# Sharing the last tile's pair evacuation out of PSUM among three engines, with a new semaphore for the third

A Trainium2 kernel in raw Bass, reviewed for correctness before it was run.

## The reference

~~~python
import numpy as np
import jax
import jax.numpy as jnp
def _softmax(x, axis=-1):
    return jax.nn.softmax(x, axis=axis)
def _gelu(x):
    return jax.nn.gelu(x, approximate=True)
def _silu(x):
    return jax.nn.silu(x)
def _sigmoid(x):
    return jax.nn.sigmoid(x)
def _layernorm(x, axis=-1, eps=1e-05):
    m = jnp.mean(x, axis=axis, keepdims=True)
    v = jnp.var(x, axis=axis, keepdims=True)
    return (x - m) / jnp.sqrt(v + eps)
def _scatter_add(tgt, idx, src, axis=0):
    return tgt.at[idx].add(src)
def _segment_sum(src, seg, n):
    return jax.ops.segment_sum(src, seg, n)
kernel_name = 'mk_dlrm_tower_d1_rec_r8_cc8c44'
def setup_inputs(seed: int=0):
    np.random.seed(seed)
    _w = jnp.asarray
    def _rec_inputs():
        import jax
        import jax.numpy as jnp
        _tk = jax.random.key(seed)
        dense_ctx = jax.random.normal(jax.random.fold_in(_tk, 190), (512, 16), jnp.float32)
        ids = jnp.stack([jax.random.randint(jax.random.fold_in(_tk, 200 + f), (512,), 0, v, jnp.int32) for f, v in enumerate([125000, 12500, 12500, 1250, 1000, 1250, 1000, 1000, 1000, 1250, 1250, 1000, 1000, 1250, 1250, 1000, 1250, 12500, 1250, 1250, 1000, 1000, 1250, 12500, 12500, 12500, 12500])], axis=1)
        tbl_0 = 0.05 * jax.random.normal(jax.random.fold_in(_tk, 500 + 0), (125000, 128), jnp.float32)
        tbl_1 = 0.05 * jax.random.normal(jax.random.fold_in(_tk, 500 + 1), (12500, 128), jnp.float32)
        tbl_2 = 0.05 * jax.random.normal(jax.random.fold_in(_tk, 500 + 2), (12500, 128), jnp.float32)
        tbl_3 = 0.05 * jax.random.normal(jax.random.fold_in(_tk, 500 + 3), (1250, 128), jnp.float32)
        tbl_4 = 0.05 * jax.random.normal(jax.random.fold_in(_tk, 500 + 4), (1000, 128), jnp.float32)
        tbl_5 = 0.05 * jax.random.normal(jax.random.fold_in(_tk, 500 + 5), (1250, 128), jnp.float32)
        tbl_6 = 0.05 * jax.random.normal(jax.random.fold_in(_tk, 500 + 6), (1000, 128), jnp.float32)
        tbl_7 = 0.05 * jax.random.normal(jax.random.fold_in(_tk, 500 + 7), (1000, 128), jnp.float32)
        tbl_8 = 0.05 * jax.random.normal(jax.random.fold_in(_tk, 500 + 8), (1000, 128), jnp.float32)
        tbl_9 = 0.05 * jax.random.normal(jax.random.fold_in(_tk, 500 + 9), (1250, 128), jnp.float32)
        tbl_10 = 0.05 * jax.random.normal(jax.random.fold_in(_tk, 500 + 10), (1250, 128), jnp.float32)
        tbl_11 = 0.05 * jax.random.normal(jax.random.fold_in(_tk, 500 + 11), (1000, 128), jnp.float32)
        tbl_12 = 0.05 * jax.random.normal(jax.random.fold_in(_tk, 500 + 12), (1000, 128), jnp.float32)
        tbl_13 = 0.05 * jax.random.normal(jax.random.fold_in(_tk, 500 + 13), (1250, 128), jnp.float32)
        tbl_14 = 0.05 * jax.random.normal(jax.random.fold_in(_tk, 500 + 14), (1250, 128), jnp.float32)
        tbl_15 = 0.05 * jax.random.normal(jax.random.fold_in(_tk, 500 + 15), (1000, 128), jnp.float32)
        tbl_16 = 0.05 * jax.random.normal(jax.random.fold_in(_tk, 500 + 16), (1250, 128), jnp.float32)
        tbl_17 = 0.05 * jax.random.normal(jax.random.fold_in(_tk, 500 + 17), (12500, 128), jnp.float32)
        tbl_18 = 0.05 * jax.random.normal(jax.random.fold_in(_tk, 500 + 18), (1250, 128), jnp.float32)
        tbl_19 = 0.05 * jax.random.normal(jax.random.fold_in(_tk, 500 + 19), (1250, 128), jnp.float32)
        tbl_20 = 0.05 * jax.random.normal(jax.random.fold_in(_tk, 500 + 20), (1000, 128), jnp.float32)
        tbl_21 = 0.05 * jax.random.normal(jax.random.fold_in(_tk, 500 + 21), (1000, 128), jnp.float32)
        tbl_22 = 0.05 * jax.random.normal(jax.random.fold_in(_tk, 500 + 22), (1250, 128), jnp.float32)
        tbl_23 = 0.05 * jax.random.normal(jax.random.fold_in(_tk, 500 + 23), (12500, 128), jnp.float32)
        tbl_24 = 0.05 * jax.random.normal(jax.random.fold_in(_tk, 500 + 24), (12500, 128), jnp.float32)
        tbl_25 = 0.05 * jax.random.normal(jax.random.fold_in(_tk, 500 + 25), (12500, 128), jnp.float32)
        tbl_26 = 0.05 * jax.random.normal(jax.random.fold_in(_tk, 500 + 26), (12500, 128), jnp.float32)
        _rk = jax.random.fold_in(_tk, 7)
        W_top1 = 0.0521996 * jax.random.normal(jax.random.fold_in(_tk, 801), (367, 512), jnp.float32)
        W_top2 = 0.0441942 * jax.random.normal(jax.random.fold_in(_tk, 802), (512, 256), jnp.float32)
        W_top3 = 0.0625 * jax.random.normal(jax.random.fold_in(_tk, 803), (256, 1), jnp.float32)
        b_top1 = jnp.zeros((512,), jnp.float32)
        b_top2 = jnp.zeros((256,), jnp.float32)
        return (dense_ctx, ids, tbl_0, tbl_1, tbl_2, tbl_3, tbl_4, tbl_5, tbl_6, tbl_7, tbl_8, tbl_9, tbl_10, tbl_11, tbl_12, tbl_13, tbl_14, tbl_15, tbl_16, tbl_17, tbl_18, tbl_19, tbl_20, tbl_21, tbl_22, tbl_23, tbl_24, tbl_25, tbl_26, W_top1, b_top1, W_top2, b_top2, W_top3)
    dense_ctx, ids, tbl_0, tbl_1, tbl_2, tbl_3, tbl_4, tbl_5, tbl_6, tbl_7, tbl_8, tbl_9, tbl_10, tbl_11, tbl_12, tbl_13, tbl_14, tbl_15, tbl_16, tbl_17, tbl_18, tbl_19, tbl_20, tbl_21, tbl_22, tbl_23, tbl_24, tbl_25, tbl_26, W_top1, b_top1, W_top2, b_top2, W_top3 = _rec_inputs()
    def _L0_rec_setup():
        import jax, jax.numpy as jnp
        import numpy as np
        def _tri_indices(num_feas):
            return np.array([i * num_feas + j for j in range(1, num_feas) for i in range(j)], dtype=np.int32)
        key = jax.random.key(seed)
        batch, num_feas, embed_dim = (2048, 27, 128)
        inputs = jax.random.normal(key, (batch, num_feas, embed_dim), dtype=jnp.float32)
        return {'inputs': inputs, 'num_feas': num_feas}
    _L0_rec_all = _L0_rec_setup()
    _L0_rec_in = {k: v for k, v in _L0_rec_all.items() if k in ()}
    del _L0_rec_all
    return {'dense_ctx': dense_ctx, 'ids': ids, 'tbl_0': tbl_0, 'tbl_1': tbl_1, 'tbl_2': tbl_2, 'tbl_3': tbl_3, 'tbl_4': tbl_4, 'tbl_5': tbl_5, 'tbl_6': tbl_6, 'tbl_7': tbl_7, 'tbl_8': tbl_8, 'tbl_9': tbl_9, 'tbl_10': tbl_10, 'tbl_11': tbl_11, 'tbl_12': tbl_12, 'tbl_13': tbl_13, 'tbl_14': tbl_14, 'tbl_15': tbl_15, 'tbl_16': tbl_16, 'tbl_17': tbl_17, 'tbl_18': tbl_18, 'tbl_19': tbl_19, 'tbl_20': tbl_20, 'tbl_21': tbl_21, 'tbl_22': tbl_22, 'tbl_23': tbl_23, 'tbl_24': tbl_24, 'tbl_25': tbl_25, 'tbl_26': tbl_26, 'W_top1': W_top1, 'b_top1': b_top1, 'W_top2': W_top2, 'b_top2': b_top2, 'W_top3': W_top3}
def reference(dense_ctx, ids, tbl_0, tbl_1, tbl_2, tbl_3, tbl_4, tbl_5, tbl_6, tbl_7, tbl_8, tbl_9, tbl_10, tbl_11, tbl_12, tbl_13, tbl_14, tbl_15, tbl_16, tbl_17, tbl_18, tbl_19, tbl_20, tbl_21, tbl_22, tbl_23, tbl_24, tbl_25, tbl_26, W_top1, b_top1, W_top2, b_top2, W_top3):
    import jax
    import jax.numpy as jnp
    def _L0_rec_ref(inputs, num_feas):
        import jax, jax.numpy as jnp
        import numpy as np
        def _tri_indices(num_feas):
            return np.array([i * num_feas + j for j in range(1, num_feas) for i in range(j)], dtype=np.int32)
        dot = jnp.einsum('bnd,bmd->bnm', inputs, inputs)
        idx = jnp.asarray(_tri_indices(num_feas))
        flat = dot.reshape(inputs.shape[0], num_feas * num_feas)
        return flat[:, idx]
    e = jnp.stack([tbl_0[ids[:, 0]], tbl_1[ids[:, 1]], tbl_2[ids[:, 2]], tbl_3[ids[:, 3]], tbl_4[ids[:, 4]], tbl_5[ids[:, 5]], tbl_6[ids[:, 6]], tbl_7[ids[:, 7]], tbl_8[ids[:, 8]], tbl_9[ids[:, 9]], tbl_10[ids[:, 10]], tbl_11[ids[:, 11]], tbl_12[ids[:, 12]], tbl_13[ids[:, 13]], tbl_14[ids[:, 14]], tbl_15[ids[:, 15]], tbl_16[ids[:, 16]], tbl_17[ids[:, 17]], tbl_18[ids[:, 18]], tbl_19[ids[:, 19]], tbl_20[ids[:, 20]], tbl_21[ids[:, 21]], tbl_22[ids[:, 22]], tbl_23[ids[:, 23]], tbl_24[ids[:, 24]], tbl_25[ids[:, 25]], tbl_26[ids[:, 26]]], axis=1)
    z = _L0_rec_ref(e, 27)
    z = z.reshape(z.shape[0], -1)
    h = jnp.concatenate([z, dense_ctx], axis=1)
    h = jnp.maximum(h @ W_top1 + b_top1, 0.0)
    h = jnp.maximum(h @ W_top2 + b_top2, 0.0)
    y = h @ W_top3
    return y
_drawn_inputs = setup_inputs
def setup_inputs(seed=0):
    import zlib
    import numpy as np
    out = dict(_drawn_inputs(seed))
    spreads = {'b_top1': (0.0, 0.1), 'b_top2': (0.0, 0.1)}
    factors = {}
    for name, (base, spread) in spreads.items():
        noise = np.random.default_rng([zlib.crc32(name.encode()), seed]).standard_normal(out[name].shape)
        drawn = base * np.exp(spread * noise) if base else spread * noise
        out[name] = jnp.asarray(drawn.astype(out[name].dtype))
    for name, factor in factors.items():
        out[name] = (out[name] * factor).astype(out[name].dtype)
    return out
~~~

## The kernel before

This version passed the check below.

~~~python
from contextlib import ExitStack
import numpy as np
import concourse.bass as bass
from concourse import mybir
F32 = mybir.dt.float32
F32R = mybir.dt.float32r
I32 = mybir.dt.int32
ALU = mybir.AluOpType
ACT = mybir.ActivationFunctionType
P = 128
QUAD = 32
QUADS = P // QUAD
LOOKED_UP_TABLES = [4, 6, 3, 7, 8, 5, 11, 12, 15, 20, 21]
PLACES = [f for f in range(27) if f not in LOOKED_UP_TABLES] + LOOKED_UP_TABLES
LOOKED_UP = [*range(27 - len(LOOKED_UP_TABLES), 27)]
ROWS_K = 125
def runs(features):
    out = []
    for n, f in enumerate(features):
        if out and out[-1][1] + out[-1][2] == f:
            out[-1][2] += 1
        else:
            out.append([n, f, 1])
    return out
SLOTS = 7
MOVED_SLOTS = 3
K_SLOTS = SLOTS - MOVED_SLOTS
SHORT = QUADS * MOVED_SLOTS - 2
GAP = QUAD - SHORT
def laid_w1(W1, pair_rows):
    n_out, CTX_ROWS = W1.shape[1], (W1.shape[0] - len(pair_rows)) // 2
    laid = np.zeros((P, K_SLOTS, n_out), W1.dtype)
    row = 0
    for j in range(1, len(PLACES)):
        a, q = divmod(j + 1, QUADS)
        at = QUAD * q + (GAP if a < MOVED_SLOTS else 0)
        laid[at:at + j, a if a < MOVED_SLOTS else a - MOVED_SLOTS] = W1[pair_rows[row:row + j]]
        row += j
    for q in range(2):
        laid[QUAD * q + GAP:QUAD * q + GAP + CTX_ROWS, 0] = W1[row:row + CTX_ROWS]
        row += CTX_ROWS
    return laid.reshape(P, -1)
def build_tower(nc, ids, ids_looked_up, dense_ctx_t, tables, W1, b1, W2, b2, W3, out):
    batch, FEATS = ids.shape
    D = tables[0].shape[1]
    TILES = batch // P
    CTX = dense_ctx_t.shape[0]
    H1, H2 = W2.shape
    H1C, H2C = H1 // P, H2 // P
    assert SLOTS == (FEATS - 1 + 1) // QUADS + 1
    UNMOVED = K_SLOTS - 1
    assert QUADS * 2 * MOVED_SLOTS - 2 <= GAP
    FIRST_SLOT = [1, 1, 0, 0]
    CTX_ROWS = CTX // 2
    assert CTX_ROWS <= SHORT
    gathered_features = [f for f in range(FEATS) if f not in LOOKED_UP]
    FGROUPS = [gathered_features[n:n + 4] for n in range(0, len(gathered_features), 4)]
    NFG = len(FGROUPS)
    def group(t, g):
        return FGROUPS[g]
    def rows_gathered(t, g):
        return 16 * sum(len(group(i, g)) for i in range(t + 1))
    NK = len(LOOKED_UP)
    assert NFG == 4
    CHS = [tables[f].shape[0] // ROWS_K for f in LOOKED_UP]
    SIZES = sorted(set(CHS))
    SPRAY = 120
    EMB_RING = 3
    RING = 3
    EARLY = 2
    WARM = 5
    DVE_CHS = [ch - 1 for ch in CHS]
    SG = QUADS
    UNITG = 8
    UNITS = P // (SG * UNITG)
    WIDTH = SG * (FEATS - 1)
    ROWS = QUAD * (SG - 1) + FEATS - 1
    with ExitStack() as ctx:
        def sb(name, shape, dt=F32):
            return ctx.enter_context(nc.sbuf_tensor(name, shape, dt))
        def pb(name, shape):
            return ctx.enter_context(nc.psum_tensor(name, shape, F32))
        def sem(name):
            return ctx.enter_context(nc.semaphore(name))
        ids_sb = sb("ids_sb", [P, TILES, FEATS], I32)
        emb = sb("emb", [P, EMB_RING, sum(map(len, FGROUPS)), D])
        embT = sb("embT", [P, TILES, P, QUAD])
        table = sb("table", [P, RING, SIZES[-1], D])
        id_rows_r = sb("id_rows_r", [P, batch], F32R)
        pick = sb("pick", [P, NK, P], F32R)
        idrel = sb("idrel", [P, 2, batch])
        hi = sb("hi", [P, 2, SIZES[-1], D], F32R)
        lo = sb("lo", [P, 2, SIZES[-1], D], F32R)
        onehot = sb("onehot", [P, 2, SIZES[-1] * batch], F32R)
        base_i = sb("base_i", [P, 2], I32)
        base_f = sb("base_f", [P, 2])
        pairs = sb("pairs", [P, 2, SLOTS, P])
        w1_sb = sb("w1_sb", [P, K_SLOTS, H1])
        w2_sb = sb("w2_sb", [P, H1C, H2])
        w3_sb = sb("w3_sb", [P, H2C])
        b1_sb = sb("b1_sb", [P, H1C])
        b2_sb = sb("b2_sb", [P, H2C])
        h1T = sb("h1T", [P, 2, H1C, P])
        h2T = sb("h2T", [P, 2, H2C, P])
        y_sb = sb("y_sb", [P, TILES])
        ident = sb("ident", [P, P])
        blank = sb("blank", [P, P])
        warm = sb("warm", [P, 1])
        chunk = sb("chunk", [P, 2])
        near = sb("near", [P, batch])
        id_rows = near[:, :].bitcast(I32)
        tr_ps = pb("tr_ps", [P, 2, 4, P])
        gram_ps = pb("gram_ps", [P, 2, UNITG, P])
        acc = pb("acc", [P, 2, 4 * P])
        ids_loaded = sem("ids_loaded")
        first_part_loaded = sem("first_part_loaded")
        table_loaded = [sem(f"table_loaded{r}") for r in range(RING)]
        gathered = [sem(f"gathered{g}") for g in range(NFG)]
        pads_zeroed = sem("pads_zeroed")
        blank_ready = sem("blank_ready")
        ident_zero = sem("ident_zero")
        ident_ready = sem("ident_ready")
        base_i_ready = sem("base_i_ready")
        base_f_ready = sem("base_f_ready")
        idrel_ready = sem("idrel_ready")
        near_ready = sem("near_ready")
        chunk_ready = sem("chunk_ready")
        weights_loaded = sem("weights_loaded")
        w1_loaded = sem("w1_loaded")
        onehot_by_dve = sem("onehot_by_dve")
        onehot_by_act = sem("onehot_by_act")
        id_rows_loaded = sem("id_rows_loaded")
        id_rows_zeroed = sem("id_rows_zeroed")
        id_rows_ready = sem("id_rows_ready")
        pick_ready = sem("pick_ready")
        ids_spread = sem("ids_spread")
        hi_ready = sem("hi_ready")
        lo_ready = sem("lo_ready")
        looked_up = sem("looked_up")
        vectors_out = sem("vectors_out")
        transposed = sem("transposed")
        embT_by = [sem("embT_by_dve"), sem("embT_by_act")]
        gram_done = sem("gram_done")
        pairs_by_dve = sem("pairs_by_dve")
        pairs_by_act = sem("pairs_by_act")
        rows_moved = [sem("rows_moved0"), sem("rows_moved1")]
        pairs_zeroed = sem("pairs_zeroed")
        ctx_loaded = sem("ctx_loaded")
        h1_done = sem("h1_done")
        relu1_by_act = sem("relu1_by_act")
        relu1_by_dve = sem("relu1_by_dve")
        h2_done = sem("h2_done")
        relu2_by_act = sem("relu2_by_act")
        relu2_by_dve = sem("relu2_by_dve")
        y_done = sem("y_done")
        y_copied = sem("y_copied")
        stored = sem("stored")
        ORDER = [(t, g) for t in range(TILES) for g in range(NFG)]
        AT_LOOKUP = {2: ORDER[0], 3: ORDER[1], 4: ORDER[2], 5: ORDER[3], 6: ORDER[4], 8: ORDER[5], 9: ORDER[6], 10: ORDER[7]}
        def tr(t, groups):
            return [("transposes", t, g) for g in groups if (t, g) in ORDER[len(AT_LOOKUP):]]
        STEPS = tr(0, range(NFG)) + tr(1, range(NFG)) + [("gram", 0, n) for n in range(UNITS)]
        for t in range(1, TILES - 1):
            STEPS += [("gram", t, 0), ("gram", t, 1)] + tr(t + 1, [0]) + [("gram", t, 2), ("h1", t - 1, None)]
            STEPS += tr(t + 1, [1]) + [("h2", t - 1, None)]
            STEPS += [("gram half 0", t, 3)] + tr(t + 1, [2]) + [("y", t - 1, None)]
            STEPS += tr(t + 1, [3]) + [("gram half 1", t, 3)]
        t = TILES - 1
        STEPS += [("gram", t, u) for u in range(UNITS)]
        STEPS += [("h1", t - 1, None), ("h1 unmoved slot", t, None), ("h2", t - 1, None), ("h1", t, None),
                  ("y", t - 1, None), ("h2", t, None), ("y", t, None)]
        MOVES = QUADS
        def parts(k):
            return [slice(0, CHS[k] // 2), slice(CHS[k] // 2, CHS[k])] if k < EARLY else [slice(0, CHS[k])]
        def parts_to(k):
            return k + min(k, EARLY)
        def one_hot(k, c):
            return onehot[0:ROWS_K, k % 2, batch * c:batch * (c + 1)]
        def spread_ps(k):
            return gram_ps[:, k % 2, 0:4, :].rearrange("p u c -> p (u c)")[:, 0:batch]
        def own(k):
            n = SIZES.index(CHS[k])
            return slice(n, n + 1)
        def tr_index(t, g):
            return t * NFG + g
        LAST = TILES - 1
        def h1_ps(t, n):
            return acc[:, n // 2, P * (n % 2):P * (n % 2 + 1)] if t < LAST else gram_ps[:, n // 2, 4 * (n % 2), :]
        def h2_ps(t, m):
            return tr_ps[:, m, 0, :] if t == LAST - 1 else acc[:, m, 2 * P:3 * P]
        def y_ps(t):
            return acc[:, 0, 3 * P + t:3 * P + t + 1] if t < LAST - 1 else gram_ps[:, 0, 0, t:t + 1]
        def h1_read(t, n):
            return H1C * t + (n + 1 if t == LAST else 2 * (n // 2 + 1))
        block = ctx.enter_context(nc.Block())
        @block.sync
        def _(sp):
            def load_table(k):
                f, r = LOOKED_UP[k], k % RING
                if k >= RING:
                    sp.wait_ge(lo_ready, parts_to(k - RING + 1))
                src = tables[f].rearrange("(p c) d -> p c d", c=CHS[k])
                for n, c in enumerate(parts(k) if k == 0 else [slice(0, CHS[k])]):
                    landed = first_part_loaded if k == 0 and n == 0 else table_loaded[r]
                    sp.dma_start(table[0:SPRAY, r, c, :], src[0:SPRAY, c, :]).then_inc(landed, 16)
                    sp.dma_start(table[SPRAY:ROWS_K, r, c, :], src[SPRAY:, c, :]).then_inc(landed, 16)
            sp.dma_start(ids_sb[:, :, :], ids.rearrange("(p t) f -> p t f", t=TILES)).then_inc(ids_loaded, 16)
            for k in range(RING):
                load_table(k)
            def load_context(t):
                for q in range(2):
                    sp.dma_start(pairs[QUAD * q:QUAD * q + CTX_ROWS, t % 2, 0, :],
                                 dense_ctx_t[CTX_ROWS * q:CTX_ROWS * (q + 1), t, :]).then_inc(ctx_loaded, 16)
            sp.dma_start(b1_sb[:, :], b1).then_inc(weights_loaded, 16)
            sp.dma_start(b2_sb[:, :], b2).then_inc(weights_loaded, 16)
            sp.dma_start(w3_sb[:, :], W3).then_inc(weights_loaded, 16)
            for k in range(RING, NK):
                load_table(k)
            sp.dma_start(w1_sb[:, :, :], W1.rearrange("p (a n) -> p a n", a=K_SLOTS)).then_inc(w1_loaded, 16)
            sp.dma_start(w2_sb[:, :, :], W2.rearrange("(c k) n -> k c n", k=P)).then_inc(weights_loaded, 16)
            sp.wait_ge(pairs_zeroed, 1)
            load_context(0)
            load_context(1)
            for t in range(TILES):
                sp.wait_ge(pairs_by_dve, UNITS * (t + 1))
                sp.wait_ge(pairs_by_act, UNITS * (t + 1))
                sp.wait_ge(ctx_loaded, 16 * 2 * min(t + 2, TILES))
                for q in range(QUADS):
                    sp.dma_start(pairs[QUAD * q + GAP:QUAD * (q + 1), t % 2, MOVED_SLOTS:2 * MOVED_SLOTS, :],
                                 pairs[QUAD * q:QUAD * q + SHORT, t % 2, 0:MOVED_SLOTS, :]).then_inc(rows_moved[t % 2], 16)
                if t + 2 < TILES:
                    sp.wait_ge(rows_moved[t % 2], 16 * MOVES * (t // 2 + 1))
                    load_context(t + 2)
            sp.wait_ge(y_copied, 2)
            sp.dma_start(out.rearrange("(p t) o -> p (t o)", t=TILES), y_sb[:, :]).then_inc(stored, 16)
            sp.wait_ge(stored, 16)
        @block.gpsimd
        def _(pool):
            for n, ch in enumerate(SIZES):
                nc.gpsimd.iota(base_i[:, n:n + 1], pattern=[[0, 1]], base=0,
                               channel_multiplier=-ch).then_inc(base_i_ready, 1)
            nc.gpsimd.memset(ident[:, :], 0.0).then_inc(ident_zero, 1)
            pool.wait_ge(ident_zero, 1)
            nc.gpsimd.affine_select(out=ident[:, :], in_=ident[:, :], compare_op=ALU.not_equal, fill=1.0,
                                    base=0, pattern=[[-1, P]], channel_multiplier=1).then_inc(ident_ready, 1)
            nc.gpsimd.memset(embT[:, 0:TILES // 2, :, FEATS:QUAD], 0.0).then_inc(pads_zeroed, 1)
            pool.wait_ge(ids_loaded, 16)
            for t in range(TILES):
                for g in range(NFG):
                    if t > 0:
                        pool.wait_ge(gathered[g], rows_gathered(t - 1, g))
                    if t >= EMB_RING:
                        pool.wait_ge(transposed, tr_index(t - EMB_RING, g) + 1)
                    for f in group(t, g):
                        pool.indirect_dma_start(emb[:, t % EMB_RING, gathered_features.index(f), :], None, tables[f],
                                                bass.IndirectOffsetOnAxis(ids_sb[:, t, f:f + 1], 0),
                                                ).then_inc(gathered[g], 16)
        @block.tensor
        def _(pe):
            def transposes(t, g):
                n = tr_index(t, g)
                pe.wait_ge(gathered[g], rows_gathered(t, g))
                if n >= 2:
                    pe.wait_ge(embT_by[n % 2], n // 2)
                first = sum(map(len, FGROUPS[:g]))
                for k in range(len(group(t, g))):
                    last = nc.tensor.transpose(tr_ps[:, n % 2, k, :], emb[:, t % EMB_RING, first + k, :], ident[:, :])
                last.then_inc(transposed, 1)
            def spread_ids(k):
                if k >= 2:
                    pe.wait_ge(idrel_ready, k - 1)
                nc.tensor.matmul(spread_ps(k), pick[:, k, :], id_rows_r[:, :],
                                 start=True, stop=True).then_inc(ids_spread, 1)
            def look_up(k):
                b = k % 2
                if k >= 2:
                    pe.wait_ge(vectors_out, k - 1)
                for c in range(CHS[k]):
                    for n, part in enumerate(parts(k)):
                        if c == part.start:
                            pe.wait_ge(hi_ready, parts_to(k) + n + 1)
                    if c < DVE_CHS[k]:
                        pe.wait_ge(onehot_by_dve, sum(DVE_CHS[:k]) + c + 1)
                    else:
                        pe.wait_ge(onehot_by_act, k + 1)
                    nc.tensor.matmul(acc[:, b, 0:batch], hi[0:ROWS_K, b, c, :], one_hot(k, c),
                                     start=(c == 0), stop=False)
                for c in range(CHS[k]):
                    for n, part in enumerate(parts(k)):
                        if c == part.start:
                            pe.wait_ge(lo_ready, parts_to(k) + n + 1)
                    last = nc.tensor.matmul(acc[:, b, 0:batch], lo[0:ROWS_K, b, c, :], one_hot(k, c),
                                            start=False, stop=(c == CHS[k] - 1))
                last.then_inc(looked_up, 1)
            def gram(t, n, groups):
                if t == 0 and n == 0:
                    pe.wait_ge(vectors_out, NK)
                    pe.wait_ge(pads_zeroed, 2)
                if n == 0:
                    count = tr_index(t + 1, 0)
                    pe.wait_ge(embT_by[0], -(-count // 2))
                    pe.wait_ge(embT_by[1], count // 2)
                u = UNITS * t + n
                if u >= 2:
                    pe.wait_ge(pairs_by_dve, u - 1)
                    pe.wait_ge(pairs_by_act, u - 1)
                vectors = embT[:, t, :, :].rearrange("d p f -> d (p f)")
                for g in groups:
                    p0 = SG * (UNITG * n + g)
                    last = nc.tensor.matmul(gram_ps[0:ROWS, u % 2, g, 0:WIDTH], vectors[:, QUAD * p0:QUAD * p0 + ROWS],
                                            embT[:, t, p0:p0 + SG, 1:FEATS], start=True, stop=True)
                if g == UNITG - 1:
                    last.then_inc(gram_done, 1)
            def h1(t, slots):
                pe.wait_ge(pairs_by_dve, UNITS * (t + 1))
                pe.wait_ge(pairs_by_act, UNITS * (t + 1))
                pe.wait_ge(w1_loaded, 16)
                for n in range(H1C):
                    for a in slots:
                        if n == 0 and a == 0:
                            pe.wait_ge(rows_moved[t % 2], 16 * MOVES * (t // 2 + 1))
                        last = nc.tensor.matmul(h1_ps(t, n),
                                                w1_sb[:, a, P * n:P * (n + 1)], pairs[:, t % 2, a + MOVED_SLOTS, :],
                                                start=(a == UNMOVED), stop=(a == UNMOVED - 1))
                    if a == UNMOVED - 1:
                        last.then_inc(h1_done, 1)
            def h2(t):
                pe.wait_ge(weights_loaded, 16 * 4)
                if t == LAST:
                    pe.wait_ge(relu1_by_act, 2 * t)
                    pe.wait_ge(relu1_by_dve, 2 * t)
                if t < LAST - 1:
                    pe.wait_ge(relu1_by_act, 2 * t + 2)
                for m in range(H2C):
                    for c in range(H1C):
                        if m == 0:
                            pe.wait_ge(relu1_by_act if c < 2 else relu1_by_dve, 2 * t + c % 2 + 1)
                        last = nc.tensor.matmul(h2_ps(t, m), w2_sb[:, c, P * m:P * (m + 1)], h1T[:, t % 2, c, :],
                                                start=(c == 0), stop=(c == H1C - 1))
                    last.then_inc(h2_done, 1)
            def y(t):
                if t == LAST - 1:
                    pe.wait_ge(relu1_by_act, 2 * TILES)
                for m in range(H2C):
                    pe.wait_ge((relu2_by_act, relu2_by_dve)[m], t + 1)
                    last = nc.tensor.matmul(y_ps(t), h2T[:, t % 2, m, :], w3_sb[:, m:m + 1],
                                            start=(m == 0), stop=(m == H2C - 1))
                last.then_inc(y_done, 1)
            pe.wait_ge(blank_ready, 1)
            for _ in range(WARM):
                nc.tensor.matmul(tr_ps[:, 1, 0, :], blank[:, :], blank[:, :], start=True, stop=True)
            pe.wait_ge(ident_ready, 1)
            pe.wait_ge(pick_ready, 1)
            pe.wait_ge(id_rows_ready, 1)
            spread_ids(0)
            spread_ids(1)
            for k in range(NK):
                if k in AT_LOOKUP:
                    transposes(*AT_LOOKUP[k])
                look_up(k)
                if k + 2 < NK:
                    spread_ids(k + 2)
            for kind, t, arg in STEPS:
                if kind == "transposes":
                    transposes(t, arg)
                elif kind == "gram":
                    gram(t, arg, range(UNITG))
                elif kind == "gram half 0":
                    gram(t, arg, range(UNITG // 2))
                elif kind == "gram half 1":
                    gram(t, arg, range(UNITG // 2, UNITG))
                elif kind == "h1 unmoved slot":
                    h1(t, [UNMOVED])
                elif kind == "h1":
                    h1(t, range(UNMOVED) if t == LAST else [UNMOVED, *range(UNMOVED)])
                elif kind == "h2":
                    h2(t)
                elif kind == "y":
                    y(t)
        def move_pairs(copy, t, n, s):
            view = gram_ps[QUAD * s:QUAD * s + FEATS - 1, (UNITS * t + n) % 2, :, :]
            c0 = (P // SG) * s + UNITG * n
            for q in range(QUADS):
                a = FIRST_SLOT[q]
                col = (FEATS - 1) * s + QUADS * a + q - 2
                src = view[:, :, col:col + QUADS * (SLOTS - 1 - a) + 1:QUADS]
                last = copy(pairs[QUAD * q:QUAD * q + FEATS - 1, t % 2, a:SLOTS, c0:c0 + UNITG],
                            src.rearrange("r g a -> r a g"))
            return last
        def move_vectors(copy, t, g):
            for k, f, n in runs(group(t, g)):
                last = copy(embT[:, t, :, f:f + n],
                            tr_ps[:, tr_index(t, g) % 2, k:k + n, :].rearrange("d f p -> d p f"))
            return last
        @block.vector
        def _(dve):
            def transposes(t, g):
                if tr_index(t, g) % 2 == 0:
                    dve.wait_ge(transposed, tr_index(t, g) + 1)
                    move_vectors(nc.vector.tensor_copy, t, g).then_inc(embT_by[0], 1)
            nc.vector.memset(blank[:, :], 0.0).then_inc(blank_ready, 1)
            for n, ch in enumerate(SIZES):
                nc.vector.memset(chunk[:, n:n + 1], -float(ch - 1)).then_inc(chunk_ready, 1)
            nc.vector.memset(id_rows_r[:, :].bitcast(F32), 0.0).then_inc(id_rows_zeroed, 1)
            dve.wait_ge(base_i_ready, 2)
            nc.vector.tensor_copy(base_f[:, :], base_i[:, :]).then_inc(base_f_ready, 1)
            dve.wait_ge(ident_ready, 1)
            nc.vector.tensor_copy(pick[:, :, :], ident[:, 0:NK].unsqueeze(2).broadcast_to([P, NK, P])).then_inc(pick_ready, 1)
            dve.wait_ge(id_rows_loaded, 16)
            dve.wait_ge(id_rows_zeroed, 1)
            nc.vector.tensor_copy(id_rows_r[0:NK, :], id_rows[0:NK]).then_inc(id_rows_ready, 1)
            nc.vector.memset(pairs[:, :, 0, :], 0.0)
            nc.vector.memset(pairs[:, :, SLOTS - 1, :], 0.0).then_inc(pairs_zeroed, 1)
            nc.vector.memset(embT[:, TILES // 2:, :, FEATS:QUAD], 0.0).then_inc(pads_zeroed, 1)
            for k in range(NK):
                r, b = k % RING, k % 2
                dve.wait_ge(idrel_ready, k + 1)
                if k >= 2:
                    dve.wait_ge(looked_up, k - 1)
                for c in range(DVE_CHS[k]):
                    nc.vector.tensor_scalar(one_hot(k, c), idrel[0:ROWS_K, b, 0:batch], float(c), None,
                                            ALU.is_equal).then_inc(onehot_by_dve, 1)
                for n, c in enumerate(parts(k)):
                    dve.wait_ge(hi_ready, parts_to(k) + n + 1)
                    nc.vector.tensor_tensor(lo[0:ROWS_K, b, c, :], table[0:ROWS_K, r, c, :], hi[0:ROWS_K, b, c, :],
                                            ALU.subtract).then_inc(lo_ready, 1)
                if k - 1 in AT_LOOKUP:
                    transposes(*AT_LOOKUP[k - 1])
            if NK - 1 in AT_LOOKUP:
                transposes(*AT_LOOKUP[NK - 1])
            for kind, t, arg in STEPS:
                if kind == "transposes":
                    transposes(t, arg)
                elif kind in ("gram", "gram half 1"):
                    if t >= 2 and arg == 0:
                        dve.wait_ge(h1_done, H1C * (t - 1))
                    dve.wait_ge(gram_done, UNITS * t + arg + 1)
                    for s in (0, 1):
                        last = move_pairs(nc.vector.tensor_copy, t, arg, s)
                    last.then_inc(pairs_by_dve, 1)
                elif kind == "h1":
                    dve.wait_ge(weights_loaded, 16 * 4)
                    for n in (2, 3):
                        dve.wait_ge(h1_done, h1_read(t, n))
                        nc.vector.tensor_scalar(h1T[:, t % 2, n, :], h1_ps(t, n), b1_sb[:, n:n + 1], 0.0,
                                                ALU.add, ALU.max).then_inc(relu1_by_dve, 1)
                elif kind == "h2":
                    dve.wait_ge(h2_done, 2 * t + 2)
                    nc.vector.tensor_scalar(h2T[:, t % 2, 1, :], h2_ps(t, 1), b2_sb[:, 1:2], 0.0,
                                            ALU.add, ALU.max).then_inc(relu2_by_dve, 1)
            dve.wait_ge(y_done, TILES)
            nc.vector.tensor_copy(y_sb[:, LAST - 1:TILES], gram_ps[:, 0, 0, LAST - 1:TILES]).then_inc(y_copied, 1)
        @block.scalar
        def _(act):
            def transposes(t, g):
                if tr_index(t, g) % 2 == 1:
                    act.wait_ge(transposed, tr_index(t, g) + 1)
                    move_vectors(nc.scalar.copy, t, g).then_inc(embT_by[1], 1)
            def vectors(k):
                act.wait_ge(looked_up, k + 1)
                nc.scalar.copy(embT[:, :, :, LOOKED_UP[k]],
                               acc[:, k % 2, 0:batch].rearrange("d (t p) -> d t p", p=P)).then_inc(vectors_out, 1)
            act.dma_start(id_rows[0:NK], ids_looked_up).then_inc(id_rows_loaded, 16)
            act.wait_ge(chunk_ready, 2)
            nc.scalar.activation(warm[:, :], chunk[:, 0:1], ACT.Square)
            act.wait_ge(base_f_ready, 1)
            for k in range(NK):
                r, b = k % RING, k % 2
                act.wait_ge(ids_spread, k + 1)
                if k >= 2:
                    act.wait_ge(looked_up, k - 1)
                nc.scalar.activation(idrel[0:ROWS_K, b, 0:batch], spread_ps(k)[0:ROWS_K, :],
                                     ACT.Identity, bias=base_f[0:ROWS_K, own(k)]).then_inc(idrel_ready, 1)
                for n, c in enumerate(parts(k)):
                    if k == 0 and n == 0:
                        act.wait_ge(first_part_loaded, 16 * 2)
                    else:
                        act.wait_ge(table_loaded[r], 16 * 2 * (k // RING + 1))
                    nc.scalar.copy(hi[0:ROWS_K, b, c, :], table[0:ROWS_K, r, c, :]).then_inc(hi_ready, 1)
                act.wait_ge(idrel_ready, k + 1)
                nc.scalar.activation(near[0:ROWS_K, 0:batch], idrel[0:ROWS_K, b, 0:batch], ACT.Square,
                                     bias=chunk[0:ROWS_K, own(k)]).then_inc(near_ready, 1)
                act.wait_ge(near_ready, k + 1)
                nc.scalar.activation(one_hot(k, CHS[k] - 1), near[0:ROWS_K, 0:batch], ACT.Relu,
                                     bias=1.0, scale=-1.0).then_inc(onehot_by_act, 1)
                if k >= 1:
                    vectors(k - 1)
                if k - 1 in AT_LOOKUP:
                    transposes(*AT_LOOKUP[k - 1])
            if NK - 1 in AT_LOOKUP:
                transposes(*AT_LOOKUP[NK - 1])
            vectors(NK - 1)
            for kind, t, arg in STEPS:
                if kind == "transposes":
                    transposes(t, arg)
                elif kind in ("gram", "gram half 1"):
                    if t >= 2 and arg == 0:
                        act.wait_ge(h1_done, H1C * (t - 1))
                    act.wait_ge(gram_done, UNITS * t + arg + 1)
                    for s in (2, 3):
                        last = move_pairs(nc.scalar.copy, t, arg, s)
                    last.then_inc(pairs_by_act, 1)
                elif kind == "h1":
                    act.wait_ge(weights_loaded, 16 * 4)
                    for n in (0, 1):
                        act.wait_ge(h1_done, h1_read(t, n))
                        nc.scalar.activation(h1T[:, t % 2, n, :], h1_ps(t, n), ACT.Relu,
                                             bias=b1_sb[:, n:n + 1]).then_inc(relu1_by_act, 1)
                elif kind == "h2":
                    act.wait_ge(h2_done, 2 * t + 1)
                    nc.scalar.activation(h2T[:, t % 2, 0, :], h2_ps(t, 0), ACT.Relu,
                                         bias=b2_sb[:, 0:1]).then_inc(relu2_by_act, 1)
            act.wait_ge(y_done, LAST - 1)
            nc.scalar.copy(y_sb[:, 0:LAST - 1], acc[:, 0, 3 * P:3 * P + LAST - 1]).then_inc(y_copied, 1)
def kernel(**inputs):
    import numpy as np
    import concourse.bacc as bacc
    from concourse.bass_utils import run_bass_kernel_spmd
    ids, ctx = inputs["ids"][:, PLACES], inputs["dense_ctx"]
    tiles = ids.shape[0] // P
    by_group = ids.reshape(QUADS, P // QUADS, tiles, -1).transpose(1, 0, 2, 3).reshape(P, tiles, -1)
    places = [(PLACES[i], PLACES[j]) for j in range(len(PLACES)) for i in range(j)]
    pair_rows = [max(ij) * (max(ij) - 1) // 2 + min(ij) for ij in places]
    laid = {
        "ids": by_group.reshape(ids.shape),
        "ids_looked_up": by_group[:, :, LOOKED_UP].transpose(2, 1, 0).reshape(-1, ids.shape[0]),
        "ctx_t": ctx.reshape(P, tiles, -1).transpose(2, 1, 0),
        "W1": laid_w1(inputs["W_top1"], pair_rows),
        "b1": inputs["b_top1"].reshape(-1, P).T,
        "W2": inputs["W_top2"],
        "b2": inputs["b_top2"].reshape(-1, P).T,
        "W3": inputs["W_top3"].reshape(-1, P).T,
    }
    feats = ids.shape[1]
    for f in range(feats):
        laid[f"tbl_{f}"] = inputs[f"tbl_{PLACES[f]}"]
    nc = bacc.Bacc("TRN2", target_bir_lowering=False, num_devices=1)
    arrays, aps = {}, {}
    for name, a in laid.items():
        a = np.ascontiguousarray(a)
        arrays[f"in_{name}"] = a
        aps[name] = nc.dram_tensor(f"in_{name}", a.shape, mybir.dt.from_np(a.dtype), kind="ExternalInput").ap()
    out = nc.dram_tensor("out_y", (ids.shape[0], 1), F32, kind="ExternalOutput").ap()
    build_tower(nc, aps["ids"], aps["ids_looked_up"], aps["ctx_t"], [aps[f"tbl_{f}"] for f in range(feats)],
                aps["W1"], aps["b1"], aps["W2"], aps["b2"], aps["W3"], out)
    r = run_bass_kernel_spmd(nc, [arrays], core_ids=[0])
    return r.results[0]["out_y"]
~~~

## The change

In the last batch tile no later tile's work remains to overlap with copying the gram products from `gram_ps` into `pairs`, so that copy likely lies on the critical path. GpSimd has finished its gathers by then, so the change gives it a quarter of the copies: destination quadrants 2 and 3 of gram rows `s` = 1 and `s` = 3. The vector and scalar engines keep the rest through `QUADS_OF`. A new semaphore, `pairs_by_pool`, tells TensorE and the row-moving DMAs when GpSimd's share is done.

~~~diff
--- before.py
+++ after.py
@@ -142,8 +142,9 @@
         embT_by = [sem("embT_by_dve"), sem("embT_by_act")]
         gram_done = sem("gram_done")
         pairs_by_dve = sem("pairs_by_dve")
         pairs_by_act = sem("pairs_by_act")
+        pairs_by_pool = sem("pairs_by_pool")
         rows_moved = [sem("rows_moved0"), sem("rows_moved1")]
         pairs_zeroed = sem("pairs_zeroed")
         ctx_loaded = sem("ctx_loaded")
         h1_done = sem("h1_done")
@@ -183,8 +184,9 @@
             return slice(n, n + 1)
         def tr_index(t, g):
             return t * NFG + g
         LAST = TILES - 1
+        QUADS_OF = [range(QUADS), range(QUADS // 2)]
         def h1_ps(t, n):
             return acc[:, n // 2, P * (n % 2):P * (n % 2 + 1)] if t < LAST else gram_ps[:, n // 2, 4 * (n % 2), :]
         def h2_ps(t, m):
             return tr_ps[:, m, 0, :] if t == LAST - 1 else acc[:, m, 2 * P:3 * P]
@@ -223,8 +225,10 @@
             load_context(1)
             for t in range(TILES):
                 sp.wait_ge(pairs_by_dve, UNITS * (t + 1))
                 sp.wait_ge(pairs_by_act, UNITS * (t + 1))
+                if t == LAST:
+                    sp.wait_ge(pairs_by_pool, UNITS)
                 sp.wait_ge(ctx_loaded, 16 * 2 * min(t + 2, TILES))
                 for q in range(QUADS):
                     sp.dma_start(pairs[QUAD * q + GAP:QUAD * (q + 1), t % 2, MOVED_SLOTS:2 * MOVED_SLOTS, :],
                                  pairs[QUAD * q:QUAD * q + SHORT, t % 2, 0:MOVED_SLOTS, :]).then_inc(rows_moved[t % 2], 16)
@@ -233,8 +237,18 @@
                     load_context(t + 2)
             sp.wait_ge(y_copied, 2)
             sp.dma_start(out.rearrange("(p t) o -> p (t o)", t=TILES), y_sb[:, :]).then_inc(stored, 16)
             sp.wait_ge(stored, 16)
+        def move_pairs(copy, t, n, s, quads):
+            view = gram_ps[QUAD * s:QUAD * s + FEATS - 1, (UNITS * t + n) % 2, :, :]
+            c0 = (P // SG) * s + UNITG * n
+            for q in quads:
+                a = FIRST_SLOT[q]
+                col = (FEATS - 1) * s + QUADS * a + q - 2
+                src = view[:, :, col:col + QUADS * (SLOTS - 1 - a) + 1:QUADS]
+                last = copy(pairs[QUAD * q:QUAD * q + FEATS - 1, t % 2, a:SLOTS, c0:c0 + UNITG],
+                            src.rearrange("r g a -> r a g"))
+            return last
         @block.gpsimd
         def _(pool):
             for n, ch in enumerate(SIZES):
                 nc.gpsimd.iota(base_i[:, n:n + 1], pattern=[[0, 1]], base=0,
@@ -254,8 +268,14 @@
                     for f in group(t, g):
                         pool.indirect_dma_start(emb[:, t % EMB_RING, gathered_features.index(f), :], None, tables[f],
                                                 bass.IndirectOffsetOnAxis(ids_sb[:, t, f:f + 1], 0),
                                                 ).then_inc(gathered[g], 16)
+            pool.wait_ge(h1_done, H1C * (LAST - 1))
+            for n in range(UNITS):
+                pool.wait_ge(gram_done, UNITS * LAST + n + 1)
+                for s in (1, 3):
+                    last = move_pairs(nc.gpsimd.tensor_copy, LAST, n, s, range(QUADS // 2, QUADS))
+                last.then_inc(pairs_by_pool, 1)
         @block.tensor
         def _(pe):
             def transposes(t, g):
                 n = tr_index(t, g)
@@ -303,8 +323,10 @@
                 u = UNITS * t + n
                 if u >= 2:
                     pe.wait_ge(pairs_by_dve, u - 1)
                     pe.wait_ge(pairs_by_act, u - 1)
+                if t == LAST and n >= 2:
+                    pe.wait_ge(pairs_by_pool, n - 1)
                 vectors = embT[:, t, :, :].rearrange("d p f -> d (p f)")
                 for g in groups:
                     p0 = SG * (UNITG * n + g)
                     last = nc.tensor.matmul(gram_ps[0:ROWS, u % 2, g, 0:WIDTH], vectors[:, QUAD * p0:QUAD * p0 + ROWS],
@@ -313,8 +335,10 @@
                     last.then_inc(gram_done, 1)
             def h1(t, slots):
                 pe.wait_ge(pairs_by_dve, UNITS * (t + 1))
                 pe.wait_ge(pairs_by_act, UNITS * (t + 1))
+                if t == LAST:
+                    pe.wait_ge(pairs_by_pool, UNITS)
                 pe.wait_ge(w1_loaded, 16)
                 for n in range(H1C):
                     for a in slots:
                         if n == 0 and a == 0:
@@ -376,18 +400,8 @@
                 elif kind == "h2":
                     h2(t)
                 elif kind == "y":
                     y(t)
-        def move_pairs(copy, t, n, s):
-            view = gram_ps[QUAD * s:QUAD * s + FEATS - 1, (UNITS * t + n) % 2, :, :]
-            c0 = (P // SG) * s + UNITG * n
-            for q in range(QUADS):
-                a = FIRST_SLOT[q]
-                col = (FEATS - 1) * s + QUADS * a + q - 2
-                src = view[:, :, col:col + QUADS * (SLOTS - 1 - a) + 1:QUADS]
-                last = copy(pairs[QUAD * q:QUAD * q + FEATS - 1, t % 2, a:SLOTS, c0:c0 + UNITG],
-                            src.rearrange("r g a -> r a g"))
-            return last
         def move_vectors(copy, t, g):
             for k, f, n in runs(group(t, g)):
                 last = copy(embT[:, t, :, f:f + n],
                             tr_ps[:, tr_index(t, g) % 2, k:k + n, :].rearrange("d f p -> d p f"))
@@ -435,9 +449,9 @@
                     if t >= 2 and arg == 0:
                         dve.wait_ge(h1_done, H1C * (t - 1))
                     dve.wait_ge(gram_done, UNITS * t + arg + 1)
                     for s in (0, 1):
-                        last = move_pairs(nc.vector.tensor_copy, t, arg, s)
+                        last = move_pairs(nc.vector.tensor_copy, t, arg, s, QUADS_OF[t == LAST and s == 1])
                     last.then_inc(pairs_by_dve, 1)
                 elif kind == "h1":
                     dve.wait_ge(weights_loaded, 16 * 4)
                     for n in (2, 3):
@@ -497,9 +511,9 @@
                     if t >= 2 and arg == 0:
                         act.wait_ge(h1_done, H1C * (t - 1))
                     act.wait_ge(gram_done, UNITS * t + arg + 1)
                     for s in (2, 3):
-                        last = move_pairs(nc.scalar.copy, t, arg, s)
+                        last = move_pairs(nc.scalar.copy, t, arg, s, QUADS_OF[t == LAST and s == 3])
                     last.then_inc(pairs_by_act, 1)
                 elif kind == "h1":
                     act.wait_ge(weights_loaded, 16 * 4)
                     for n in (0, 1):
~~~

## The check

The check is the build for the chip, then a run in the instruction-level simulator with its race detector on. The run must end, and the outputs must be finite and agree with the reference within bounds. The ways it can end:

A. it passes
B. a data race: two accesses to the same memory (SBUF, PSUM or DRAM) that nothing orders, a PSUM bank conflict among them
C. a semaphore race: a wait that different increments can meet, or an increment or clear that is not ordered with a wait and can change what the wait sees
D. deadlock or hang: instructions wait on each other for ever, whether the build finds the cycle, the simulator stops, or the run times out
E. NaN or inf turns up in an output or on the way
F. wrong values: finite, but they differ from the reference by more than the check allows
G. a read of memory that was never written or still holds another tile's data, or an access out of bounds
H. the build refuses the kernel: no space, an operand or instruction that the hardware rules do not allow, or a check of the builder such as low-precision accumulation
I. the chip stops the program with an error

## The review, before the run

**The doubtful place: the operands of the new GpSimd copies.** The new loop calls `move_pairs(nc.gpsimd.tensor_copy, LAST, n, s, range(QUADS // 2, QUADS))`. Inside `move_pairs` the source is `view = gram_ps[QUAD * s:QUAD * s + FEATS - 1, (UNITS * t + n) % 2, :, :]`. `gram_ps` is made by `pb`, that is `nc.psum_tensor`, so GpSimd is given a PSUM source. The Trainium skill's "PSUM — Partial Sum Buffer" page says GpSimd has no PSUM port for reading or writing, and that the back end's verifier rejects any GpSimd instruction with a PSUM operand.

In the version before, GpSimd issued only `iota`, `memset`, `affine_select` and indirect DMAs. All of these touch SBUF or DRAM. `move_pairs` served only DVE and ScalarE, which do reach PSUM. The emission is unconditional: UNITS = 128/(4·8) = 4 units, two values of `s` and two quadrants give 16 illegal copies. No SBUF staging copy stands in between.

**Bank sharing, if the operand were allowed.** Earlier, DVE read partition quadrants 0 and 1 and ScalarE read 2 and 3, so the two never met in a bank × quadrant. Now GpSimd reads source quadrant 1 while DVE may be reading quadrant 1 of the same two banks, and likewise quadrant 3 against ScalarE. For each unit all of them wait on `gram_done`, not on each other. This is a second weakness, but it matters only after the build.

**Semaphore counts.**
- `pairs_by_pool` gets one increment per unit, 4 in all. `sp.wait_ge(pairs_by_pool, UNITS)` and the same wait in `h1` need 4, so they are met.
- Before gram units 2 and 3 of the last tile, `pe.wait_ge(pairs_by_pool, n - 1)` asks for 1 and 2. Those are the units that used the same half of `gram_ps`.
- GpSimd waits for `gram_done` ≥ 12 + n + 1, as DVE and ScalarE do.
- Only the last of the four copies per unit increments. Each GpSimd core runs its instructions in order and completion joins all eight cores, so that covers the earlier three.

**Deadlock.** GpSimd queues every gather before the new loop. Its wait `h1_done >= H1C * (LAST - 1)` = 8 is met by `h1(0)` and `h1(1)`, which precede the last tile's grams in `STEPS`. No cycle was found.

**Reuse of `pairs[:, 1]`.** The tile-1 contents are last read by `h1(1)`, and the `h1_done` wait covers that. The context rows sit in slot 0 of quadrants 0 and 1. GpSimd writes quadrants 2 and 3, so they do not meet.

**Reuse of `gram_ps` for the last h1 and y.** The `h1` wait on `pairs_by_pool` precedes the overwrite. Safe.

**Row moves.** The SP DMAs of the last tile read `pairs` slots 0 to 2 after the new wait. Safe.

**Coverage and indices.** For `s` 0 and 2, `QUADS_OF[False]` gives all four quadrants. For `s` 1 and 3 it gives quadrants 0 and 1, and GpSimd takes 2 and 3. Nothing is missed or written twice. The largest source column is 26·3 + 1 + 24 = 103, inside WIDTH = 104.

**Python scope.** `move_pairs` moved above the GpSimd block and is defined before its first use. `QUADS_OF` is indexed by a bool, which is valid.

**Space.** No buffer was added. PSUM remains at 4 + 2 + 2 = 8 banks, and one semaphore is added.

**Numerics.** The copies are fp32 to fp32, with no change of values.

The place that deserves the least trust is the GpSimd `tensor_copy` out of `gram_ps`. The synchronisation around it is sound, but the engine cannot reach the memory.

Chances: A 2%, B 4%, C 0.5%, D 0.5%, E 0.5%, F 1%, G 0.5%, H 90%, I 1%.

Forecast: H

## The result

The version was refused by the build.

~~~text
ValueError: I-354 (InstTensorCopy): ins[0], tensor 'gram_ps', is in PSUM, which the Pool engine (nc.gpsimd) cannot read or write, and the compiler refuses it. Issue this instruction on nc.vector or nc.scalar, or give it a tensor in SBUF
  line 558, in kernel: build_tower(nc, aps["ids"], aps["ids_looked_up"], aps["ctx_t"], [aps[f"tbl_{f}"] for f in range(feats)],
  line 251, in build_tower: @block.gpsimd
  line 276, in _: last = move_pairs(nc.gpsimd.tensor_copy, LAST, n, s, range(QUADS // 2, QUADS))
  line 248, in move_pairs: last = copy(pairs[QUAD * q:QUAD * q + FEATS - 1, t % 2, a:SLOTS, c0:c0 + UNITG],
~~~

## Why

**The fault.** The change gives GpSimd a share of the copies out of `gram_ps`. At the end of the `@block.gpsimd` function it adds `last = move_pairs(nc.gpsimd.tensor_copy, LAST, n, s, range(QUADS // 2, QUADS))`. `move_pairs` takes its source from `view = gram_ps[QUAD * s:QUAD * s + FEATS - 1, (UNITS * t + n) % 2, :, :]`. `gram_ps` comes from `pb("gram_ps", ...)`, and `pb` calls `nc.psum_tensor`, so each of these copies reads PSUM.

GpSimd has no port to PSUM. The Trainium skill's "PSUM — Partial Sum Buffer" page gives it neither read nor write access and says the back end's verifier refuses such an instruction.

**How the message comes about.** The message names an `InstTensorCopy` whose `ins[0]`, tensor `gram_ps`, is in PSUM, which the Pool engine cannot read or write. The traceback starts in `kernel` and runs through the `@block.gpsimd` function and the added call to the `copy(...)` line in `move_pairs`. The refusal concerns the source operand. The destination, `pairs`, is made by `sb` and lies in SBUF. The error is raised while the kernel is being built, so nothing was simulated.

The same `copy(...)` line is legal when `copy` is `nc.vector.tensor_copy` or `nc.scalar.copy`; the version before used it that way and passed. The helper takes the engine's copy as an argument, so its own text does not show which engine reads PSUM.

The added loop is unconditional. It makes UNITS = 4 units, two values of `s` and two quadrants, or 16 copies, all with the same kind of source. No index or order of events could make one of them legal.

**Repair (not run).** No repair is shown. One that the evidence supports gives the work back to the engines that reach PSUM:
- Remove the tail added to the `@block.gpsimd` function, from `pool.wait_ge(h1_done, H1C * (LAST - 1))` to the increment of `pairs_by_pool`. This alone removes the illegal operand.
- Pass `range(QUADS)` in both remaining calls of `move_pairs`, in place of `QUADS_OF[...]`. Otherwise quadrants 2 and 3 of `s` = 1 and `s` = 3 are never copied in the last tile.
- Remove the waits on `pairs_by_pool` in the SP block, in `gram` and in `h1`. With nobody to increment it, they would never be met.

This is in substance the version before, which passed. It cures the fault rather than silencing the check, but it gives up the sharing. Moving the definition of `move_pairs` and declaring `pairs_by_pool` have nothing to do with the refusal and could stay.

Having DVE or ScalarE first copy the data into SBUF for GpSimd would also satisfy the rule (not run), but those engines would still read the same PSUM data.

**Not settled.** The build stopped at this instruction. Nothing shown tests the new waits or the values of the last tile.

## On a chip

The kernel cannot reach a chip in this form, because the build refuses it. The objection reflects a hardware limit, not only a checker's rule: the Trainium skill's "GPSIMD Engine Reference" lists no PSUM access for this engine. What silicon would do with such an instruction is not shown.

## The review in hindsight

The review found the fault and forecast H, the case that occurred. The deciding step was to follow the engine argument of `move_pairs` to its source: "`gram_ps` is made by `pb`, that is `nc.psum_tensor`, so GpSimd is given a PSUM source". It then compared this with what GpSimd had issued before, which touched only SBUF or DRAM, and noted that the new copies are unconditional with no SBUF staging between. That closed the ways around the rule.

One sentence claims too much. "The synchronisation around it is sound" sits badly with the review's own remark that GpSimd and DVE, and GpSimd and ScalarE, would read the same source quadrant of the same banks, with no wait that orders one engine's reads against the other's. No run tested that synchronisation, since the build stopped earlier, so it stays a reading of the code.

## What to carry to other kernels

When work moves to another engine, check first that the engine can reach the memory of every operand, before counting semaphores. GpSimd cannot read or write PSUM, so evacuating a matmul result belongs to the vector or scalar engine. A helper that takes the copy function as an argument hides this, so trace each call's source back to the allocation, `sbuf_tensor` or `psum_tensor`.
